# A change to a kernel

A Trainium2 kernel in Tile. Each change is traced through the code before it is run; then its result is given, and at the end why.

## The inputs

From the reference program:

~~~python
kernel_name = 'mk_adj_resnorm_d2_adj_128_4f014b'
~~~

The reference program's inputs, by name, type and shape:

~~~text
x: float32 [16, 1024, 128]
adj: float32 [16, 1024, 1024]
nodemask: float32 [16, 1024]
L0_gnn_weight: float32 [4, 128, 128]
L0_gnn_w_ih: float32 [4, 384, 128]
L0_gnn_w_hh: float32 [4, 384, 128]
L0_gnn_b_ih: float32 [4, 384]
L0_gnn_b_hh: float32 [4, 384]
L1_gnn_Wr1: float32 [128, 128]
L1_gnn_Wx1: float32 [128, 128]
L1_gnn_b1: float32 [128]
L1_gnn_g1: float32 [128]
L1_gnn_be1: float32 [128]
L1_gnn_Wr2: float32 [128, 128]
L1_gnn_Wx2: float32 [128, 128]
L1_gnn_b2: float32 [128]
L1_gnn_g2: float32 [128]
L1_gnn_be2: float32 [128]
L1_gnn_Wr3: float32 [128, 128]
L1_gnn_Wx3: float32 [128, 128]
L1_gnn_b3: float32 [128]
L1_gnn_g3: float32 [128]
L1_gnn_be3: float32 [128]
L1_gnn_Wl: float32 [384, 128]
L1_gnn_bl: float32 [128]
~~~

## The kernel

This version passes the check below. Parts that the changes do not touch are left out, as marked.

~~~python
from contextlib import ExitStack
import concourse.bass as bass
import concourse.tile as tile
from concourse import mybir
from concourse.masks import make_identity
# ... lines 6 to 15 stand in the diff
B = 16
N = 1024
C = 128
NB = N // P
HF = 512
L0 = 4
ROW = 141
# ... lines 23 to 28 stand in the diff
    return bass.AP(tensor=ap_row.tensor, offset=ap_row.offset, ap=[[0, P], [1, n]])
class Dilate:
    def __init__(self, ctx, tc, cst, adj, not_r):
        self.tc, self.nc, self.cst, self.adj, self.not_r = tc, tc.nc, cst, adj, not_r
        nc = self.nc
        pool = lambda name, **k: ctx.enter_context(tc.tile_pool(name=name, **k))
        self.one = pool("d_one", bufs=1)
        self.two = pool("d_two", bufs=2)
        self.small = pool("d_small", bufs=3)
        self.dram = pool("d_dram", bufs=1, space=DRAM)
        self.ps = pool("d_ps", bufs=1, space=PSUM)
        self.removed = [self.dram.tile([N, N], BF, name=f"rt{b}") for b in range(B)]
        self.coef = self.one.tile([B, ROW], F32, name="coef")
        nc.vector.memset(self.coef, 1.0)
        nc.vector.memset(self.coef[:, TAIL + 1:TAIL + 2], -1.0)
        nc.vector.memset(self.coef[:, TAIL + 2:TAIL + 3], -0.5)
        nc.vector.memset(self.coef[:, TAIL + 5:TAIL + 6], 2.0)
        self.stage = self.one.tile([P, B, ROW], BF, name="stage")
        for i, v in ((1, -8.5), (2, 1.0), (3, MAGIC), (4, -MAGIC), (5, 0.0)):
            nc.vector.memset(self.stage[:, :, TAIL + i:TAIL + i + 1], v)
        self.counts = self.one.tile([P, B, NB], F32, name="counts")
        self.free = {}
    def load(self, k, b):
        nc, n0 = self.nc, k * P
        a = self.two.tile([P, N], F32, name="d_a")
        nc.sync.dma_start(a, self.adj[b, n0:n0 + P, :])
        ns = self.one.tile([P, N], U8, name=f"ns{b}")
        self.free[b] = ns
        nc.gpsimd.tensor_scalar(ns[:, n0:], a[:, n0:], 0.0, None, op0=ALU.is_le)
        if k:
            rt = self.two.tile([P, N], BF, name="d_rt")
            nc.sync.dma_start(rt[:, :n0], self.removed[b][n0:n0 + P, :n0])
            nc.vector.scalar_tensor_tensor(ns[:, :n0], a[:, :n0], 0.0, rt[:, :n0],
                                           op0=ALU.is_le, op1=ALU.max)
        nc.vector.tensor_reduce(self.counts[:, b, :], ns.rearrange("p (k j) -> p k j", k=NB),
                                axis=AX.X, op=ALU.add)
        nc.gpsimd.tensor_scalar(self.stage[:, b, k:k + P], ns[:, n0:n0 + P], -1.0, 1.0,
                                op0=ALU.mult, op1=ALU.add)
    def start_chain(self, k):
        nc, st = self.nc, self.stage
# ... lines 69 to 80 left out
    def chain_step(self, k, t):
# ... lines 82 to 93 left out
        lo, hi = k + t + 1, k + P
# ... lines 95 to 103 left out
        col = S[:, t + 1:, k + t]
        nc.vector.scalar_tensor_tensor(col, r[:, :m], 0.0, col, op0=ALU.is_equal, op1=ALU.mult)
    def end_chain(self, k):
        nc = self.nc
        pt = self.ps.tile([P, 4, B], F32, name="d_tr")
        for i in range(4):
            nc.tensor.transpose(pt[:, i, :], self.par[:, :, i], self.cst["ident"][:B, :B])
# ... lines 111 to 119 left out
    def rank(self, k, b):
        nc, n0, row, ns = self.nc, k * P, self.row, self.free[b]
# ... lines 122 to 128 left out
        nc.scalar.activation(x, rk, AF.Identity, bias=row[:, 4, b:b + 1], scale=row[:, 0, b:b + 1])
        nc.scalar.activation(y, rk, AF.Identity, bias=row[:, 5, b:b + 1])
        nc.gpsimd.tensor_tensor(x, x, y, ALU.mult)
        return x
    def remove(self, k, b, x):
        nc, n0, row, ns = self.nc, k * P, self.row, self.free[b]
        nr = self.two.tile([P, N], BF, name="d_nr")
# ... lines 136 to 138 left out
        if later:
            pt = self.ps.tile([P, NB - 1, P], BF, name="d_tr")
            for i in range(later):
                c0 = n0 + (i + 1) * P
                nc.tensor.transpose(pt[:, i, :], nr[:, c0:c0 + P], self.cst["ident_b"])
            rt = self.two.tile([P, NB - 1, P], BF, name="d_rt2")
            nc.scalar.activation(rt[:, :later, :], pt[:, :later, :], AF.Copy, bias=1.0, scale=-1.0)
            nc.sync.dma_start(rows_of(self.removed[b][n0 + P:, n0:n0 + P]), rt[:, :later, :])
    def steps(self):
        for b in range(B):
            self.load(0, b)
            yield 3.0
        for k in range(NB):
            self.start_chain(k)
            for t in range(P):
                self.chain_step(k, t)
                yield 1.9
            self.end_chain(k)
            x = {}
            for i in range(B + 3):
                if i < B:
                    x[i] = self.rank(k, i)
                if 1 <= i <= B:
                    self.remove(k, i - 1, x.pop(i - 1))
                if i >= 3 and k + 1 < NB:
                    self.load(k + 1, i - 3)
                yield 5.0
class Gru:
    def __init__(self, ctx, tc, cst, x, adj, weight, w_ih, w_hh, b_ih, b_hh, summed):
        self.tc, self.nc, self.cst = tc, tc.nc, cst
        self.x, self.adj, self.summed = x, adj, summed
        nc = self.nc
        pool = lambda name, **k: ctx.enter_context(tc.tile_pool(name=name, **k))
# ... lines 172 to 177 stand in the diff
        nc.sync.dma_start(self.w, weight.rearrange("l c d -> c l d"))
        self.wi = self.one.tile([C, L0, 3, C], F32, name="gwi")
        self.wh = self.one.tile([C, L0, 3, C], F32, name="gwh")
        for src, dst in ((w_ih, self.wi), (w_hh, self.wh)):
            for l in range(L0):
                t = self.wk.tile([C, 3, C], F32, name="g_w_in")
                nc.sync.dma_start(t, src[l].rearrange("(g p) c -> p g c", p=C))
                pt = self.ps2.tile([P, 4, P], F32, name="g_hw")
                for g in range(3):
                    nc.tensor.transpose(pt[:, g, :], t[:, g, :], cst["ident"])
                nc.vector.tensor_copy(dst[:, l], pt[:, :3, :])
        self.bi = self.one.tile([C, L0 * 3], F32, name="gbi")
        self.bh = self.one.tile([C, L0 * 3], F32, name="gbh")
        for src, dst in ((b_ih, self.bi), (b_hh, self.bh)):
            t = self.wk.tile([L0 * 3, C], F32, name="g_b_in")
            nc.sync.dma_start(t, src.rearrange("l (g c) -> (l g) c", c=C))
            pt = self.ps2.tile([P, 4, P], F32, name="g_hw")
            nc.tensor.transpose(pt[:, 0, :L0 * 3], t, cst["ident"][:L0 * 3, :L0 * 3])
            nc.vector.tensor_copy(dst, pt[:, 0, :L0 * 3])
        self.bs = self.one.tile([C, L0 * 3], F32, name="gbs")
        nc.vector.tensor_add(self.bs, self.bi, self.bh)
    def load_x(self, b):
        xr = self.one.tile([P, NB, C], F32, name="g_x")
        self.nc.sync.dma_start(xr, rows_of(self.x[b]))
        return xr
    def load_adj(self, b, j):
        a = self.adjp.tile([P, N], F32, name="g_a")
        self.nc.sync.dma_start(a, self.adj[b, j * P:(j + 1) * P, :])
        return a
    def steps(self):
        nc, cst = self.nc, self.cst
        nxt = [self.load_adj(0, j) for j in range(NB)]
        for b in range(B):
            xr, adj = self.load_x(b), nxt
            nxt = []
            h = []
            for f in range(2):
                pt = self.ps2.tile([P, 4, P], F32, name="g_hw")
                for i in range(4):
                    nc.tensor.transpose(pt[:, i, :], xr[:, 4 * f + i, :], cst["ident"])
                ht = self.wk.tile([C, HF], F32, name="g_h", bufs=5)
                nc.scalar.copy(ht, pt.rearrange("p a b -> p (a b)"))
                h.append(ht)
            yield 3.0
            for l in range(L0):
                hw = []
                for f in range(2):
                    pt = self.ps2.tile([P, 4, C], F32, name="g_hw")
                    for i in range(4):
                        nc.tensor.matmul(pt[:, i, :], h[f][:, i * P:(i + 1) * P], self.w[:, l, :],
                                         start=True, stop=True)
                    ht = self.wk.tile([P, 4, C], F32, name="g_hws", bufs=3)
                    nc.scalar.copy(ht, pt)
                    hw.append(ht)
                yield 2.0
# ... lines 233 to 239 stand in the diff
                                         start=(j == 0), stop=(j == NB - 1))
                        if last:
                            nxt.append(self.load_adj(b + 1, j))
                    m = self.wk.tile([C, HF], F32, name="g_ms")
                    nc.scalar.copy(m, pm)
                    yield 7.0
                    gate = []
                    for g in range(2):
                        pg = self.ps3.tile([C, HF], F32, name="g_g")
                        nc.tensor.matmul(pg, self.wh[:, l, g, :], h[f], start=True, stop=False)
                        nc.tensor.matmul(pg, self.wi[:, l, g, :], m, start=False, stop=True)
                        s = self.wk.tile([C, HF], F32, name=f"g_s{g}")
                        nc.scalar.activation(s, pg, AF.Sigmoid, bias=self.bs[:, 3 * l + g:3 * l + g + 1])
                        gate.append(s)
                    r, z = gate
                    ph = self.ps3.tile([C, HF], F32, name="g_g")
                    nc.tensor.matmul(ph, self.wh[:, l, 2, :], h[f], start=True, stop=True)
                    px = self.ps3.tile([C, HF], F32, name="g_g")
                    nc.tensor.matmul(px, self.wi[:, l, 2, :], m, start=True, stop=True)
                    nc.vector.scalar_tensor_tensor(r, ph, self.bh[:, 3 * l + 2:3 * l + 3], r,
                                                   op0=ALU.add, op1=ALU.mult)
                    nc.vector.tensor_add(r, px, r)
                    nc.scalar.activation(r, r, AF.Tanh, bias=self.bi[:, 3 * l + 2:3 * l + 3])
                    hn = self.wk.tile([C, HF], F32, name="g_h", bufs=5)
                    nc.gpsimd.tensor_tensor(hn, h[f], r, ALU.subtract)
# ... lines 265 to 269 left out
            for f in range(2):
                pt = self.ps2.tile([P, 4, P], F32, name="g_hw")
                for i in range(4):
                    nc.tensor.transpose(pt[:, i, :], h[f][:, i * P:(i + 1) * P], cst["ident"])
                for i in range(4):
                    k = 4 * f + i
                    nc.vector.scalar_tensor_tensor(xr[:, k, :], pt[:, i, :], cst["mask"][:, k, b:b + 1],
                                                   xr[:, k, :], op0=ALU.mult, op1=ALU.add)
            nc.sync.dma_start(rows_of(self.summed[b]), xr)
            yield 3.0
def interleave(streams):
    live = [[g, total, 0.0] for g, total in streams]
    while live:
        s = min(live, key=lambda s: s[2] / s[1])
        try:
            s[2] += next(s[0])
        except StopIteration:
            live.remove(s)
class Norm:
    def __init__(self, nc, pool, eps):
        self.nc, self.pool, self.eps = nc, pool, eps
    def __call__(self, out, rows):
        nc = self.nc
        st = self.pool.tile([P, NB, 6], F32, name="ln_st")
        mv = self.pool.tile([P, NB, 2], F32, name="ln_mv")
        for k in range(NB):
            nc.vector.bn_stats(st[:, k, :], rows[:, k, :])
        for k in range(NB):
            nc.vector.bn_aggr(mv[:, k, :], st[:, k, :])
        rs = self.pool.tile([P, NB], F32, name="ln_rs")
        nc.scalar.activation(rs, mv[:, :, 1], AF.Sqrt, bias=self.eps)
        nc.vector.reciprocal(rs, rs)
# ... lines 302 to 308 stand in the diff
    one = pool("s_one", bufs=1)
    keep = pool("s_keep", bufs=1)
    wk = pool("s_wk", bufs=2)
    dram = pool("s_dram", bufs=1, space=DRAM)
    ps2 = pool("s_ps2", bufs=2, space=PSUM)
    wr = one.tile([C, 3, C], F32, name="wr")
    wx = one.tile([C, 3, C], F32, name="wx")
    wl = one.tile([C, 3, C], F32, name="wl")
    for i in range(3):
        nc.sync.dma_start(wr[:, i, :], W[2 * i])
        nc.sync.dma_start(wx[:, i, :], W[2 * i + 1])
    nc.sync.dma_start(wl, Wl.rearrange("(k c) e -> c k e", c=C))
    blb = one.tile([P, C], F32, name="blb")
    nc.sync.dma_start(blb, bcast_row(bl, C))
    vr = one.tile([9, C], F32, name="vr")
    for i, v in enumerate(vec):
        nc.sync.dma_start(vr[i:i + 1, :], v.rearrange("(o c) -> o c", o=1))
    vt = one.tile([C, 9], F32, name="vt")
    pv = ps2.tile([P, 4, P], F32, name="s_tr")
    nc.tensor.transpose(pv[:, 0, :9], vr, ident[:9, :9])
    nc.vector.tensor_copy(vt, pv[:, 0, :9])
    ones = one.tile([P, P], F32, name="ones")
    nc.vector.memset(ones, 1.0)
    eps = one.tile([P, 1], F32, name="eps")
# ... lines 333 to 338 left out
    def transposed(src, n, evac):
        pt = ps2.tile([P, 4, P], F32, name="s_tr")
        for i in range(4):
            nc.tensor.transpose(pt[:, i, :], src(i), ident)
        dst = wk.tile([P, 4, P], F32, name=n, bufs=3)
        evac(dst, pt)
        return dst
    def sage(l, b, rows, ht, at, rd, mf, stats, psa, pso):
# ... lines 347 to 352 left out
        for f in range(2):
# ... lines 354 to 361 left out
            bias = vt[:, 3 * l:3 * l + 1]
# ... lines 363 to 397 left out
    with ExitStack() as c1:
        atp = pool("a_at", c1, bufs=3)
        nrp = pool("a_nr", c1, bufs=3)
        ld = pool("a_ld", c1, bufs=2)
        pse = pool("a_pse", c1, bufs=2, space=PSUM)
        psa = pool("a_psa", c1, bufs=1, space=PSUM)
        pso = pool("a_pso", c1, bufs=2, space=PSUM)
        stats = one.tile([C, 2 * B, 6], F32, name="bn_st0")
        for b in range(B):
            s = ld.tile([P, NB, C], F32, name="a_s")
            nc.sync.dma_start(s, rows_of(summed[b]))
            nr = []
            for f in range(2):
                t = nrp.tile([P, 4, N], BF, name="a_nr")
                nc.sync.dma_start(t, rows_of(not_r[b][f * HF:(f + 1) * HF, :]))
                nr.append(t)
            norm(s, s)
            nc.sync.dma_start(rows_of(x1[b]), s)
            ht = [transposed(lambda i: s[:, 4 * f + i, :], "s_t4",
                             lambda d, p: nc.scalar.copy(d, p)).rearrange("p a b -> p (a b)")
                  for f in range(2)]
            rows = [s[:, 4 * f:4 * f + 4, :] for f in range(2)]
            at4 = [atp.tile([P, 4, N], F32, name="a_at") for _ in range(2)]
            at = [at4[j // 4][:, j % 4, :] for j in range(NB)]
# ... lines 422 to 427 stand in the diff
                    for i in range(4):
                        j = 4 * f + i
                        nc.tensor.transpose(pe[:, i, :], a[:, j * P:(j + 1) * P], ident)
                    nc.vector.tensor_mul(at4[f][:, :, k * P:(k + 1) * P], pe,
                                         nr[f][:, :, k * P:(k + 1) * P])
            rd = wk.tile([P, N], F32, name="s_rd", bufs=1)
            for f in range(2):
                pd = pso.tile([P, HF], F32, name="s_o")
                for j in range(NB):
                    nc.tensor.matmul(pd, ones, at[j][:, f * HF:(f + 1) * HF],
                                     start=(j == 0), stop=(j == NB - 1))
                nc.vector.tensor_scalar(rd[:, f * HF:(f + 1) * HF], pd, 1.0, None, op0=ALU.max)
            nc.vector.reciprocal(rd, rd)
            nc.sync.dma_start(rdeg[b], rd[0:1, :])
            for f in range(2):
                nc.sync.dma_start(adj_t[b][4 * f:4 * f + 4].rearrange("k p n -> p k n"), at4[f])
            mf = row_tile("s_mf", mask[b])
            sage(0, b, rows, ht, at, rd, mf, stats, psa, pso)
        affine = batch_norm(0, stats)
    acc_pool = pool("s_acc", bufs=1)
    acc = [None] * B
    def project(l, b, ht, pp):
        for f in range(2):
            po = pp.tile([C, HF], F32, name="s_p")
# ... lines 452 to 458 left out
    with ExitStack() as c2:
# ... lines 460 to 463 left out
        for l in (1, 2):
            stats = one.tile([C, 2 * B, 6], F32, name=f"bn_st{l}")
            for b in range(B):
# ... lines 467 to 471 left out
                rd = row_tile("s_rd", rdeg[b])
                mf = row_tile("s_mf", mask[b])
                ht = normed(b)
                rows = [transposed(lambda i: ht[f][:, i * P:(i + 1) * P], "s_t4",
# ... lines 476 to 479 left out
    with ExitStack() as c3:
        ld = pool("c_ld", c3, bufs=2)
        psp = pool("c_psp", c3, bufs=2, space=PSUM)
        for b in range(B):
            s = ld.tile([P, NB, C], F32, name="c_x")
            nc.sync.dma_start(s, rows_of(x1[b]))
            ht = normed(b)
            project(2, b, ht, psp)
            for f in range(2):
                pt = ps2.tile([P, 4, P], F32, name="s_tr")
                for i in range(4):
                    nc.tensor.transpose(pt[:, i, :], acc[b][f][:, i * P:(i + 1) * P], ident)
                for i in range(4):
                    k = 4 * f + i
                    m = cst["mask"][:, k, b:b + 1]
                    y = wk.tile([P, C], F32, name="c_y")
                    nc.vector.scalar_tensor_tensor(y, pt[:, i, :], m, blb, op0=ALU.mult, op1=ALU.add)
                    nc.vector.scalar_tensor_tensor(s[:, k, :], y, m, s[:, k, :],
                                                   op0=ALU.mult, op1=ALU.add)
            norm(s, s)
            nc.sync.dma_start(rows_of(out[b]), s)
def make_consts(tc, one, wk, ps, nodemask):
    nc = tc.nc
    ident = one.tile([P, P], F32, name="ident")
    make_identity(nc, ident)
    ident_b = one.tile([P, P], BF, name="ident_b")
    nc.vector.tensor_copy(ident_b, ident)
    one_col = one.tile([P, 1], BF, name="one_col")
    nc.vector.memset(one_col, 1.0)
    nm = wk.tile([B, N], F32, name="nm_in")
    nc.sync.dma_start(nm, nodemask)
    pm = ps.tile([P, NB, B], F32, name="nm_ps")
    for k in range(NB):
        nc.tensor.transpose(pm[:, k, :], nm[:, k * P:(k + 1) * P], ident[:B, :B])
    mask = one.tile([P, NB, B], F32, name="mask")
    nc.vector.tensor_copy(mask, pm)
    t = wk.tile([P, NB, B], F32, name="nm_t")
    nc.vector.tensor_scalar(t, mask, 0.0, 4106.0, op0=ALU.is_equal, op1=ALU.mult)
# ... lines 518 to 536 stand in the diff
        with ExitStack() as c:
            gru = Gru(c, tc, cst, x, adj, weight, w_ih, w_hh, b_ih, b_hh, summed)
            dil = Dilate(c, tc, cst, adj, not_r)
            c.enter_context(tc.manual_schedule(engines={mybir.EngineType.DVE}))
# ... lines 541 to 546 stand in the diff
        + ["L1_gnn_Wl", "L1_gnn_bl"])
def kernel(**inputs):
    import numpy as _np
    import concourse.bacc as _bacc
    from concourse.bass_utils import run_bass_kernel_spmd as _run
    nc = _bacc.Bacc("TRN2", target_bir_lowering=False, num_devices=1)
    arrays, ap = {}, {}
    for name in _INS:
        a = _np.ascontiguousarray(inputs[name])
        arrays[f"in_{name}_dram"] = a
        ap[name] = nc.dram_tensor(f"in_{name}_dram", a.shape, mybir.dt.from_np(a.dtype),
                                  kind="ExternalInput").ap()
    out = nc.dram_tensor("out_0_dram", (B, N, C), F32, kind="ExternalOutput").ap()
    with tile.TileContext(nc) as tc:
        kernel_body(
            tc, ap["x"], ap["adj"], ap["nodemask"],
            *[ap[f"L0_gnn_{n}"] for n in ("weight", "w_ih", "w_hh", "b_ih", "b_hh")],
            W=[ap[f"L1_gnn_{n}{i}"] for i in (1, 2, 3) for n in ("Wr", "Wx")],
            vec=[ap[f"L1_gnn_{n}{i}"] for i in (1, 2, 3) for n in ("b", "g", "be")],
            Wl=ap["L1_gnn_Wl"], bl=ap["L1_gnn_bl"], out=out)
    r = _run(nc, [arrays], core_ids=[0])
    return r.results[0]["out_0_dram"]
~~~

## The check

Each version is built for the chip and then run in the instruction-level simulator with its race detector on. The run must end, and the outputs must be finite and agree with the reference within bounds. A version can fail by a data race, a semaphore race, a deadlock, NaN or inf, wrong values, a read of memory that it has not written, or a refusal by the build. The simulator fills memory that was never written with NaN and refuses most reads of bytes that still belong to an earlier tile. Tile gives a tile its slot at its first write; tiles of one tag take their slots in the order in which the code first writes them, while other ready work may be reordered; a deadlock over slots is found when the kernel is built.

## Change 1, to the kernel above

~~~diff
--- before.py
+++ after.py
@@ -6,10 +6,14 @@
 from concourse._compat import with_exitstack
 F32 = mybir.dt.float32
 BF = mybir.dt.bfloat16
+F16 = mybir.dt.float16
+FR = mybir.dt.float32r
+I32 = mybir.dt.int32
 U8 = mybir.dt.uint8
 AF = mybir.ActivationFunctionType
 ALU = mybir.AluOpType
 AX = mybir.AxisListType
+ET = mybir.EngineType
 PSUM = bass.MemoryType.PSUM
 DRAM = bass.MemoryType.DRAM
 P = 128
@@ -23,6 +27,7 @@
 TAIL = 135
 RKW = 144
 MAGIC = 8388608.0
+HALVES = 4194304.0
 def rows_of(ap):
     return ap.rearrange("(k p) c -> p k c", p=P)
 def bcast_row(ap_row, n):
@@ -172,6 +177,7 @@
         self.one = pool("g_one", bufs=1)
         self.adjp = pool("g_adj", bufs=10)
         self.wk = pool("g_wk", bufs=2)
+        self.ps1 = pool("g_ps1", bufs=1, space=PSUM)
         self.ps2 = pool("g_ps2", bufs=2, space=PSUM)
         self.ps3 = pool("g_ps3", bufs=3, space=PSUM)
         self.w = self.one.tile([C, L0, C], F32, name="gw")
@@ -233,7 +239,7 @@
                 new = []
                 for f in range(2):
                     cols = slice(f * HF, (f + 1) * HF)
-                    pm = self.ps2.tile([C, HF], F32, name="g_m")
+                    pm = self.ps1.tile([C, HF], F32, name="g_m")
                     last = l == L0 - 1 and f == 1 and b + 1 < B
                     for j in range(NB):
                         nc.tensor.matmul(pm, hw[j // 4][:, j % 4, :], adj[j][:, cols],
@@ -302,7 +308,7 @@
         for k in range(NB):
             nc.vector.tensor_scalar(out[:, k, :], rows[:, k, :], mv[:, k, 0:1], rs[:, k:k + 1],
                                     op0=ALU.subtract, op1=ALU.mult)
-def sage_layers(ctx, tc, cst, adj, mask, not_r, summed, x1, W, vec, Wl, bl, out):
+def sage_layers(ctx, tc, cst, adj, mask, not_r, summed, x1, W, vec, Wl, bl, out, bad=None):
     nc = tc.nc
     ident = cst["ident"]
     pool = lambda name, c=ctx, **k: c.enter_context(tc.tile_pool(name=name, **k))
@@ -422,6 +428,11 @@
             for k in range(NB):
                 a = ld.tile([P, N], F32, name="a_a")
                 nc.sync.dma_start(a, adj[b, k * P:(k + 1) * P, :])
+                if bad is not None:
+                    junk = ld.tile([P, N], F16, name="a_junk", bufs=1)
+                    c = B // FixPoint.G * NB + b * NB + k
+                    nc.vector.scalar_tensor_tensor(junk, a, 0.0, a, op0=ALU.is_gt, op1=ALU.not_equal,
+                                                   accum_out=bad[:, c:c + 1])
                 nc.vector.scalar_tensor_tensor(a, a, 0.0, nr[k // 4][:, k % 4, :], op0=ALU.max, op1=ALU.mult)
                 for f in range(2):
                     pe = pse.tile([P, 4, P], F32, name="a_pe")
@@ -518,19 +529,418 @@
     first = one.tile([P, NB, B], BF, name="first")
     nc.vector.tensor_scalar(first, t, -10.0, None, op0=ALU.add)
     return {"ident": ident, "ident_b": ident_b, "one_col": one_col, "mask": mask, "first": first}
-@with_exitstack
-def kernel_body(ctx: ExitStack, tc: tile.TileContext, x, adj, nodemask,
-                            weight, w_ih, w_hh, b_ih, b_hh, W, vec, Wl, bl, out):
+class FixPoint:
+    G = 4
+    LOTS = 6
+    def __init__(self, ctx, tc, cst, adj, not_r, bad):
+        self.tc, self.nc, self.cst, self.adj, self.not_r, self.bad = tc, tc.nc, cst, adj, not_r, bad
+        nc, G = self.nc, self.G
+        pool = lambda name, **k: ctx.enter_context(tc.tile_pool(name=name, **k))
+        self.one = pool("f_one", bufs=1)
+        self.two = pool("f_two", bufs=1)
+        self.rows = pool("f_rows", bufs=self.LOTS)
+        self.wide = pool("f_wide", bufs=3)
+        self.rts = pool("f_rts", bufs=4)
+        self.small = pool("f_small", bufs=2)
+        self.ps = pool("f_ps", bufs=1, space=PSUM)
+        tri = self.one.tile([P, P], F32, name="f_tri32")
+        nc.vector.memset(tri, 1.0)
+        nc.gpsimd.affine_select(tri, tri, pattern=[[1, P]], compare_op=ALU.is_ge, fill=0.0,
+                                base=0, channel_multiplier=-1)
+        self.tri = self.one.tile([P, P], BF, name="f_tri")
+        nc.vector.tensor_copy(self.tri, tri)
+        self.first = self.one.tile([P, NB, B], F32, name="f_first")
+        nc.vector.tensor_scalar(self.first, cst["mask"], 0.0, -8192.0, op0=ALU.is_equal, op1=ALU.mult)
+        self.zero = self.one.tile([P, 1], F32, name="f_zero")
+        nc.vector.memset(self.zero, 0.0)
+        self.const = self.one.tile([P, 3, G], F32, name="f_const")
+        for i, v in enumerate((0.0, 1.0, HALVES)):
+            nc.vector.memset(self.const[:, i, :], v)
+        self.todo = [(k, b0) for b0 in range(0, B, G) for k in range(NB)]
+        self.loaded = {}
+        self.left = {}
+    def load(self, c):
+        nc, i, g = self.nc, c // self.G, c % self.G
+        if i >= len(self.todo):
+            return
+        k, b0 = self.todo[i]
+        a = self.rows.tile([P, N], F32, name="f_a")
+        nc.sync.dma_start(a, self.adj[b0 + g, k * P:(k + 1) * P, :])
+        self.loaded[i, g] = a
+    def params(self, num):
+        nc, G = self.nc, self.G
+        q = self.small.tile([P, 4, G], F32, name="f_q")
+        t = self.small.tile([P, 2, G], F32, name="f_t")
+        zero, one, halves = (self.const[:, i, :] for i in range(3))
+        stt = nc.vector.scalar_tensor_tensor
+        stt(t[:, 0, :], num, 0.25 + 2.0 ** -14, halves, op0=ALU.mult, op1=ALU.add)
+        stt(q[:, 0, :], num, 10.5, one, op0=ALU.is_gt, op1=ALU.mult)
+        stt(t[:, 1, :], t[:, 0, :], HALVES, q[:, 0, :], op0=ALU.subtract, op1=ALU.mult)
+        stt(q[:, 1, :], t[:, 1, :], -3.0, zero, op0=ALU.mult, op1=ALU.add)
+        stt(q[:, 2, :], num, 1.5, t[:, 1, :], op0=ALU.is_le, op1=ALU.max)
+        return q
+    def read_back(self, i, g):
+        if i >= len(self.todo) or not self.todo[i][0]:
+            return
+        k, b0 = self.todo[i]
+        rt = self.rts.tile([P, NB - 1, P], BF, name="f_rt")
+        self.nc.sync.dma_start(rt[:, :k, :], self.not_r[b0 + g, :k * P, k * P:k * P + P]
+                               .rearrange("(j p) n -> p j n", p=P))
+        self.left[i, g] = rt
+    def turn(self, i, g):
+        k = self.todo[i][0]
+        if k:
+            rt = self.left.pop((i, g))
+            pt = self.ps.tile([P, NB, P], BF, name="f_tr")
+            for j in range(k):
+                self.nc.tensor.transpose(pt[:, j, :], rt[:, j, :], self.cst["ident_b"])
+            self.pt = pt
+    def count(self, i, g, a, rank):
+        nc = self.nc
+        k, b0 = self.todo[i]
+        if k:
+            nc.vector.tensor_mul(a[:, :k * P], a[:, :k * P], self.pt[:, :k, :].rearrange("p k n -> p (k n)"))
+        start = self.first[:, k, b0 + g:b0 + g + 1]
+        nc.vector.tensor_copy(rank[:, g, 0:1], start)
+        nc.vector.tensor_tensor_scan(rank[:, g, 1:N + 1], self.zero.to_broadcast([P, N]), a,
+                                     start, op0=ALU.add, op1=ALU.add)
+    def steps(self):
+        nc, G = self.nc, self.G
+        for c in range(self.LOTS):
+            self.load(c)
+        end = None
+        for i, (k, b0) in enumerate(self.todo):
+            n0 = k * P
+            diag = slice(n0, n0 + P)
+            after = slice(n0 + 1, n0 + 1 + P)
+            a = [self.loaded.pop((i, g)) for g in range(G // 2)]
+            rank = self.two.tile([P, G, N + 2], F16, name="f_rank")
+            if end:
+                end(2)
+                self.read_back(i, 1)
+                end(3)
+            a += [self.loaded.pop((i, g)) for g in range(G // 2, G)]
+            yield
+            if end:
+                end(4)
+                self.read_back(i, 2)
+                self.read_back(i, 3)
+            yield
+            self.turn(i, 0)
+            self.count(i, 0, a[0], rank)
+            yield
+            self.turn(i, 1)
+            yield
+            self.count(i, 1, a[1], rank)
+            yield
+            self.turn(i, 2)
+            self.count(i, 2, a[2], rank)
+            yield
+            low = self.small.tile([P, G, P], BF, name="f_low")
+            for g in range(G):
+                nc.gpsimd.affine_select(low[:, g, :], a[g][:, diag], pattern=[[-1, P]],
+                                        compare_op=ALU.is_gt, fill=0.0, base=0, channel_multiplier=1)
+            yield
+            self.turn(i, 3)
+            self.count(i, 3, a[3], rank)
+            yield
+            pt = self.ps.tile([P, G, P], BF, name="f_pd")
+            for g in range(G):
+                nc.tensor.transpose(pt[:, g, :], low[:, g, :], self.cst["ident_b"])
+            yield
+            yield
+            q = self.params(rank[:, :, N])
+            u = self.diag_u(rank[:, :, after], q)
+            yield
+            both = self.small.tile([P, G, P], BF, name="f_both")
+            for g in range(G):
+                nc.vector.tensor_mul(both[:, g, :], a[g][:, diag], pt[:, g, :])
+            yield
+            x = self.removed(u, q, both)
+            yield
+            yield
+            rd = self.small.tile([P, G, P], F16, name="f_rd")
+            pd, num = self.less(x, rank)
+            q = self.params(num)
+            nc.vector.tensor_sub(rd, rank[:, :, after], pd)
+            u = self.diag_u(rd, q)
+            yield
+            yield
+            x = self.removed(u, q, both)
+            yield
+            pd, num = self.less(x, rank)
+            q = self.params(num)
+            if k + 1 < NB:
+                dn = self.small.tile([P, G], F32, name="f_dn")
+                nc.vector.tensor_mul(dn, pd[:, :, P - 1], q[:, 0, :])
+                nc.vector.tensor_sub(q[:, 3, :], q[:, 1, :], dn)
+            nc.vector.tensor_sub(rank[:, :, after], rank[:, :, after], pd)
+            us = {}
+            self.wide_u(k, 0, us, rank, q)
+            self.wide_u(k, 1, us, rank, q)
+            yield
+            s = self.small.tile([P, G, P], BF, name="f_s")
+            def end(g, i=i, k=k, b0=b0, n0=n0, diag=diag, us=us, q=q, a=a, s=s, x=x, both=both):
+                if g == G:
+                    nc.gpsimd.tensor_tensor(s, s, x, ALU.add)
+                    junk = self.small.tile([P, G, P], F16, name="f_ud")
+                    nc.vector.scalar_tensor_tensor(junk, s, 1.0, both, op0=ALU.mult, op1=ALU.not_equal,
+                                                   accum_out=self.bad[:, i:i + 1])
+                    return
+                nr = self.wide.tile([P, N], BF, name="f_nr")
+                nc.vector.scalar_tensor_tensor(nr, us[g], q[:, 2, g:g + 1], a[g],
+                                               op0=ALU.not_equal, op1=ALU.is_ge)
+                nc.sync.dma_start(self.not_r[b0 + g, n0:n0 + P, :], nr)
+                self.load(G * i + g + self.LOTS)
+                nc.gpsimd.tensor_tensor(s[:, g, :], nr[:, diag], both[:, g, :], ALU.mult)
+            end(0)
+            self.wide_u(k, 2, us, rank, q)
+            self.wide_u(k, 3, us, rank, q)
+            yield
+            self.read_back(i + 1, 0)
+            end(1)
+            yield
+        for g in range(2, G + 1):
+            end(g)
+    def diag_u(self, rd, q):
+        u = self.small.tile([P, self.G, P], F16, name="f_ud")
+        for g in range(self.G):
+            self.nc.scalar.activation(u[:, g, :], rd[:, g, :], AF.Abs, bias=q[:, 1, g:g + 1],
+                                      scale=q[:, 0, g:g + 1])
+        return u
+    def removed(self, u, q, both):
+        x = self.small.tile([P, self.G, P], BF, name="f_x")
+        for g in range(self.G):
+            self.nc.vector.scalar_tensor_tensor(x[:, g, :], u[:, g, :], q[:, 2, g:g + 1], both[:, g, :],
+                                                op0=ALU.is_equal, op1=ALU.mult)
+        return x
+    def less(self, x, rank):
+        pd = self.ps.tile([P, self.G, P], F32, name="f_pd")
+        for g in range(self.G):
+            self.nc.tensor.matmul(pd[:, g, :], x[:, g, :], self.tri, start=True, stop=True)
+        num = self.small.tile([P, self.G], F32, name="f_num")
+        self.nc.vector.tensor_sub(num, rank[:, :, N], pd[:, :, P - 1])
+        return pd, num
+    def wide_u(self, k, g, us, rank, q):
+        nc, n1 = self.nc, k * P + P
+        u = self.wide.tile([P, N], F16, name="f_u")
+        nc.scalar.activation(u[:, :n1], rank[:, g, 1:1 + n1], AF.Abs,
+                             bias=q[:, 1, g:g + 1], scale=q[:, 0, g:g + 1])
+        if k + 1 < NB:
+            nc.scalar.activation(u[:, n1:], rank[:, g, 1 + n1:N + 1], AF.Abs,
+                                 bias=q[:, 3, g:g + 1], scale=q[:, 0, g:g + 1])
+        us[g] = u
+class Gated:
+    def __init__(self, ctx, tc, cst, x, adj, weight, w_ih, w_hh, b_ih, b_hh, summed):
+        self.tc, self.nc, self.cst = tc, tc.nc, cst
+        self.x, self.adj, self.summed = x, adj, summed
+        nc = self.nc
+        pool = lambda name, **k: ctx.enter_context(tc.tile_pool(name=name, **k))
+        self.one = pool("h_one", bufs=1)
+        self.adjp = pool("h_adj", bufs=NB)
+        self.wk = pool("h_wk", bufs=2)
+        self.ps1 = pool("h_ps1", bufs=1, space=PSUM)
+        self.ps3 = pool("h_ps3", bufs=3, space=PSUM)
+        self.wi = self.one.tile([C, L0, 3, C], F32, name="h_wi")
+        self.wh = self.one.tile([C, L0, 3, C], F32, name="h_wh")
+        self.bi = self.one.tile([C, L0 * 3], F32, name="h_bi")
+        self.bh = self.one.tile([C, L0 * 3], F32, name="h_bh")
+        self.bs = self.one.tile([C, L0 * 3], F32, name="h_bs")
+        self.prepare(weight, w_ih, w_hh, b_ih, b_hh)
+    def prepare(self, weight, w_ih, w_hh, b_ih, b_hh):
+        nc, ident = self.nc, self.cst["ident"]
+        tr = lambda: self.ps1.tile([P, 4, P], F32, name="h_tr")
+        for l in range(L0):
+            w = self.wk.tile([C, 1, C], F32, name="h_w")
+            nc.sync.dma_start(w[:, 0, :], weight[l])
+            pt = tr()
+            nc.tensor.transpose(pt[:, 0, :], w[:, 0, :], ident)
+            wt = self.wk.tile([C, C], F32, name="h_wt")
+            nc.vector.tensor_copy(wt, pt[:, 0, :])
+            for src, dst in ((w_ih, self.wi), (w_hh, self.wh)):
+                t = self.wk.tile([C, 3, C], F32, name="h_w_in")
+                nc.sync.dma_start(t, src[l].rearrange("(g p) c -> p g c", p=C))
+                pt = tr()
+                for g in range(3):
+                    nc.tensor.transpose(pt[:, g, :], t[:, g, :], ident)
+                nc.vector.tensor_copy(dst[:, l], pt[:, :3, :])
+            pt = tr()
+            nc.tensor.matmul(pt[:, :3, :], wt, self.wi[:, l], start=True, stop=True)
+            nc.vector.tensor_copy(self.wi[:, l], pt[:, :3, :])
+        for src, dst in ((b_ih, self.bi), (b_hh, self.bh)):
+            t = self.wk.tile([L0 * 3, C], F32, name="h_b_in")
+            nc.sync.dma_start(t, src.rearrange("l (g c) -> (l g) c", c=C))
+            pt = tr()
+            nc.tensor.transpose(pt[:, 0, :L0 * 3], t, ident[:L0 * 3, :L0 * 3])
+            nc.vector.tensor_copy(dst, pt[:, 0, :L0 * 3])
+        nc.vector.tensor_add(self.bs, self.bi, self.bh)
+    def stream(self, s):
+        return self.Stream(self, s)
+    class Stream:
+        def __init__(self, top, s):
+            self.top, self.s, self.nc, self.b = top, s, top.nc, s
+            self.hi = top.wk.tile([P, NB, C], FR, name=f"h_hi{s}", bufs=1)
+            self.lo = top.wk.tile([P, NB, C], FR, name=f"h_lo{s}", bufs=1)
+            self.ht = top.wk.tile([C, N], F32, name=f"h_h{s}", bufs=1)
+            self.adj, self.x = [None] * NB, {}
+        def load_adj(self, b, j):
+            if b < B:
+                self.adj[j] = self.top.adjp.tile([P, N], FR, name=f"h_a{self.s}")
+                self.nc.gpsimd.dma_start(self.adj[j], self.top.adj[b, j * P:(j + 1) * P, :])
+        def load_x(self, b):
+            if b < B:
+                self.x[b] = self.top.wk.tile([P, NB, C], F32, name="h_x", bufs=3)
+                self.nc.sync.dma_start(self.x[b], rows_of(self.top.x[b]))
+        def split(self, f, src, whole):
+            nc = self.nc
+            rows = slice(4 * f, 4 * f + 4)
+            nc.scalar.copy(self.hi[:, rows, :], src)
+            if whole is not src:
+                nc.scalar.copy(whole, src)
+            nc.gpsimd.tensor_tensor(self.lo[:, rows, :], whole, self.hi[:, rows, :].bitcast(F32), ALU.subtract)
+        def turn(self, f):
+            pt = self.top.ps1.tile([P, 4, P], F32, name="h_tr")
+            for i in range(4):
+                k = 4 * f + i
+                self.nc.tensor.transpose(pt[:, i, :], self.ht[:, k * P:(k + 1) * P], self.top.cst["ident"])
+            return pt
+        def next_layer(self, f):
+            self.split(f, self.turn(f), self.top.wk.tile([P, 4, P], F32, name="h_w"))
+        def begin(self, f):
+            nc = self.nc
+            x = self.x[self.b]
+            pt = self.top.ps1.tile([P, 4, P], F32, name="h_tr")
+            for i in range(4):
+                nc.tensor.transpose(pt[:, i, :], x[:, 4 * f + i, :], self.top.cst["ident"])
+            nc.scalar.copy(self.ht[:, f * HF:(f + 1) * HF], pt.rearrange("p a b -> p (a b)"))
+        def begin_rows(self):
+            x = self.x[self.b]
+            for f in range(2):
+                rows = slice(4 * f, 4 * f + 4)
+                self.split(f, x[:, rows, :], x[:, rows, :])
+        def finish(self, f):
+            nc, b = self.nc, self.b
+            x, mask = self.x[b], self.top.cst["mask"]
+            pt = self.turn(f)
+            y = self.top.wk.tile([P, 4, P], F32, name="h_w")
+            for i in range(4):
+                nc.scalar.activation(y[:, i, :], pt[:, i, :], AF.Copy, scale=mask[:, 4 * f + i, b:b + 1])
+            rows = slice(4 * f, 4 * f + 4)
+            nc.gpsimd.tensor_tensor(x[:, rows, :], x[:, rows, :], y, ALU.add)
+            if f == 1:
+                nc.sync.dma_start(rows_of(self.top.summed[b]), self.x.pop(b))
+    def layer(self, st, l, aside):
+        nc, wk, ps1 = self.nc, self.wk, self.ps1
+        half = [slice(f * HF, (f + 1) * HF) for f in range(2)]
+        pm = [ps1.tile([C, HF], F32, name=f"h_m{f}") for f in range(2)]
+        n = 0
+        for part in (st.hi, st.lo):
+            for j in range(NB):
+                if j % 4 == 0:
+                    aside(n)
+                    n += 1
+                for f in range(2):
+                    nc.tensor.matmul(pm[f], part[:, j, :], st.adj[j][:, half[f]],
+                                     start=(j == 0 and part is st.hi), stop=(j == NB - 1 and part is st.lo))
+        aside(4)
+        ms = []
+        for f in range(2):
+            m = wk.tile([C, HF], F32, name="h_ms")
+            nc.scalar.copy(m, pm[f])
+            ms.append(m)
+        bias = lambda t, g: t[:, 3 * l + g:3 * l + g + 1]
+        w = lambda t, g: t[:, l, g, :]
+        def gate(*mm):
+            pg = self.ps3.tile([C, HF], F32, name="h_g")
+            for i, (lhs, rhs) in enumerate(mm):
+                nc.tensor.matmul(pg, lhs, rhs, start=(i == 0), stop=(i == len(mm) - 1))
+            return pg
+        for f in range(2):
+            h, m = st.ht[:, half[f]], ms[f]
+            r = wk.tile([C, HF], F32, name="h_r")
+            z = wk.tile([C, HF], F32, name="h_z")
+            zh = wk.tile([C, HF], F32, name="h_zh")
+            pr = gate((w(self.wh, 0), h), (w(self.wi, 0), m))
+            nc.scalar.activation(r, pr, AF.Sigmoid, bias=bias(self.bs, 0))
+            ph = gate((w(self.wh, 2), h))
+            nc.vector.scalar_tensor_tensor(r, ph, bias(self.bh, 2), r, op0=ALU.add, op1=ALU.mult)
+            px = gate((w(self.wi, 2), m))
+            nc.vector.tensor_add(r, px, r)
+            nc.scalar.activation(r, r, AF.Tanh, bias=bias(self.bi, 2))
+            aside(5 if f == 0 else 7)
+            pz = gate((w(self.wh, 1), h), (w(self.wi, 1), m))
+            nc.scalar.activation(z, pz, AF.Sigmoid, bias=bias(self.bs, 1))
+            nc.gpsimd.tensor_tensor(zh, z, h, ALU.mult)
+            nc.vector.scalar_tensor_tensor(r, z, 1.0, r, op0=ALU.subtract, op1=ALU.mult)
+            nc.gpsimd.tensor_tensor(h, zh, r, ALU.subtract)
+            aside(6 if f == 0 else 8)
+    def run(self, steps):
+        streams = [self.stream(s) for s in range(2)]
+        for st in streams:
+            for j in range(NB):
+                st.load_adj(st.b, j)
+            st.load_x(st.b)
+        first = streams[0]
+        first.begin_rows()
+        for f in range(2):
+            first.begin(f)
+        for b0 in range(0, B, 2):
+            for l in range(L0):
+                for s in range(2):
+                    st, ot = streams[s], streams[1 - s]
+                    self.layer(st, l, self.beside(ot, l, s, b0, steps))
+        last = streams[1]
+        for f in range(2):
+            last.finish(f)
+        for _ in steps:
+            pass
+    def beside(self, ot, l, s, b0, steps):
+        before = l if s == 0 else l + 1
+        if before in (0, L0):
+            old = not (s == 0 and b0 == 0)
+            new = not (s == 1 and b0 + 2 >= B)
+            jobs = {5: [], 6: [], 7: [], 8: []}
+            nxt = ot.b + 2 if old else ot.b
+            def begin_rows():
+                ot.b = nxt
+                ot.begin_rows()
+                ot.begin(0)
+            if old:
+                jobs[5].append(lambda: ot.finish(0))
+                jobs[6].append(lambda: ot.finish(1))
+                for j in range(NB):
+                    jobs.setdefault(j // 2, []).append(lambda j=j: ot.load_adj(nxt, j))
+            if new:
+                jobs[7].append(begin_rows)
+                jobs[8].append(lambda: ot.begin(1))
+        else:
+            jobs = {5: [lambda: ot.next_layer(0)], 6: [lambda: ot.next_layer(1)]}
+            if before == L0 - 1:
+                jobs[8] = [lambda: ot.load_x(ot.b + 2)]
+        def aside(n):
+            next(steps, None)
+            for job in jobs.get(n, ()):
+                job()
+            if n == 8:
+                next(steps, None)
+        return aside
+def flagged(tc, one, bad):
     nc = tc.nc
-    flagp = ctx.enter_context(tc.tile_pool(name="flagp", bufs=1))
-    ft = flagp.tile([1, 1], mybir.dt.int32, name="flag")
-    nc.vector.memset(ft, 1)
-    flag = nc.values_load(ft[0:1, 0:1], min_val=0, max_val=1, skip_runtime_bounds_check_because="flag")
-    with tc.If(flag > 0), ExitStack() as ctx:
-        one = ctx.enter_context(tc.tile_pool(name="consts", bufs=1))
+    with tc.tile_pool(name="l_wk", bufs=1) as wk, tc.tile_pool(name="l_ps", bufs=1, space=PSUM) as ps:
+        t = wk.tile([P, 1], F32, name="l_max")
+        nc.vector.tensor_reduce(t, bad, axis=AX.X, op=ALU.max)
+        nc.vector.tensor_scalar(t, t, 0.0, None, op0=ALU.not_equal)
+        col = wk.tile([P, 1], F32, name="l_col")
+        nc.vector.memset(col, 1.0)
+        pt = ps.tile([P, 1], F32, name="l_sum")
+        nc.tensor.matmul(pt[:1], t, col, start=True, stop=True)
+        f = one.tile([1, 1], I32, name="l_flag")
+        nc.vector.tensor_scalar(f, pt[:1], 0.5, None, op0=ALU.is_gt)
+    return nc.values_load(f[0:1, 0:1], min_val=0, max_val=1,
+                          skip_runtime_bounds_check_because="0 or 1 by is_gt")
+def general(tc, cst, x, adj, nodemask, weight, w_ih, w_hh, b_ih, b_hh, W, vec, Wl, bl, out):
+    with ExitStack() as ctx:
         dram = ctx.enter_context(tc.tile_pool(name="dram", bufs=1, space=DRAM))
-        with tc.tile_pool(name="c_wk", bufs=1) as wk, tc.tile_pool(name="c_ps", bufs=1, space=PSUM) as ps:
-            cst = make_consts(tc, one, wk, ps, nodemask)
         not_r = [dram.tile([N, N], BF, name=f"nr{b}") for b in range(B)]
         summed = [dram.tile([N, C], F32, name=f"sum{b}") for b in range(B)]
         x1 = [dram.tile([N, C], F32, name=f"x1_{b}") for b in range(B)]
@@ -541,6 +951,28 @@
             interleave([(dil.steps(), 16 * 3.0 + NB * (P * 1.9 + (B + 3) * 5.0)),
                         (gru.steps(), B * (6.0 + L0 * 26.0))])
         sage_layers(ctx, tc, cst, adj, nodemask, not_r, summed, x1, W, vec, Wl, bl, out)
+@with_exitstack
+def kernel_body(ctx: ExitStack, tc: tile.TileContext, x, adj, nodemask,
+                            weight, w_ih, w_hh, b_ih, b_hh, W, vec, Wl, bl, out):
+    nc = tc.nc
+    one = ctx.enter_context(tc.tile_pool(name="consts", bufs=1))
+    with tc.tile_pool(name="c_wk", bufs=1) as wk, tc.tile_pool(name="c_ps", bufs=1, space=PSUM) as ps:
+        cst = make_consts(tc, one, wk, ps, nodemask)
+    bad = one.tile([P, B // FixPoint.G * NB + B * NB], F32, name="bad")
+    with ExitStack() as ctx:
+        dram = ctx.enter_context(tc.tile_pool(name="e_dram", bufs=1, space=DRAM))
+        not_r = dram.tile([B, N, N], BF, name="e_nr")
+        summed = [dram.tile([N, C], F32, name=f"e_sum{b}") for b in range(B)]
+        x1 = [dram.tile([N, C], F32, name=f"e_x1_{b}") for b in range(B)]
+        with ExitStack() as c:
+            gru = Gated(c, tc, cst, x, adj, weight, w_ih, w_hh, b_ih, b_hh, summed)
+            fix = FixPoint(c, tc, cst, adj, not_r, bad)
+            c.enter_context(tc.manual_schedule(engines={ET.PE, ET.DVE, ET.Activation, ET.Pool, ET.SP}))
+            gru.run(fix.steps())
+        sage_layers(ctx, tc, cst, adj, nodemask, [not_r[b] for b in range(B)], summed, x1, W, vec,
+                    Wl, bl, out, bad)
+    with tc.If(flagged(tc, one, bad) > 0):
+        general(tc, cst, x, adj, nodemask, weight, w_ih, w_hh, b_ih, b_hh, W, vec, Wl, bl, out)
 _INS = (["x", "adj", "nodemask"]
         + [f"L0_gnn_{n}" for n in ("weight", "w_ih", "w_hh", "b_ih", "b_hh")]
         + [f"L1_gnn_{n}{i}" for i in (1, 2, 3) for n in ("Wr", "Wx", "b", "g", "be")]
~~~

### Trace

1. The diff in order.
   - New dtype names, `ET` and `HALVES`.
   - `Gru`: tag `g_m` moves from a 2-buffer PSUM pool to a 1-buffer one.
   - `sage_layers`: argument `bad`, and tag `a_junk` (F16, 2048 bytes) with `accum_out` into column `B // G * NB + b * NB + k`.
   - `FixPoint`: pools `f_*`, PSUM tags `f_tr` and `f_pd`, DRAM `not_r`, columns `bad[:, i]`.
   - `Gated`: pools `h_*`, PSUM tags `h_tr`, `h_m0`, `h_m1`, `h_g`, two streams, and `h_x` with `bufs=3`.
   - `flagged`, then `general` under `tc.If`, and a `kernel_body` that puts PE, DVE, Activation, Pool and SP under `manual_schedule`.

2. PSUM. `Gated` has `h_tr`, `h_m0`, `h_m1` (3 banks) and `h_g` x3, which makes 6. `f_tr` is 8·128·2 = 2048 bytes, one bank. `f_pd` is at most 4·128·4 = 2048 bytes, one bank. The total is 8, and the Trainium skill's PSUM page gives 8. In `general`, `g_m` gives a bank back. This closes.

3. SBUF in the fast phase, bytes per partition.
   - `h_one`: 12288 + 192 = 12480. `h_adj`: 2·8·4096 = 65536.
   - `h_wk`: `h_w` 4096, `h_wt` 1024, `h_w_in` 3072, `h_b_in` 1024, hi/lo 16384, `h_h` 8192, `h_x` 12288, `h_ms` 4096, r/z/zh 12288. Sum 62464.
   - `f_one` 1376, `f_two` 8224, `f_rows` 24576, `f_wide` 12288, `f_rts` 7168, `f_small` 2·6304 = 12608.
   - Constants with `bad` and `l_flag`: 2240.

   The total is 208960. The Trainium skill's SBUF page leaves about 208 KiB. It fits by about 3,900.

4. Operands. `load_adj` casts F32 to float32r in a DMA issued from `nc.gpsimd`, and the skill's DMA page allows a cast only there. No Pool instruction touches PSUM: `split` subtracts SBUF `whole` and `hi`, and `finish` adds SBUF `y`. `tensor_sub(rank, rank, pd)` has one PSUM input. Nothing is refused here on the printed lines.

5. Are `bad` and `q[:, 3, :]` written before they are read? `end(4)` writes columns 0..31, one per entry of `todo`, and the last comes from the loop after the for. `sage_layers` writes 32 + b·8 + k, up to 159. `for _ in steps: pass` exhausts the generator. `q[:, 3, :]` is read only under `k + 1 < NB`, the same condition that writes it. Closed.

6. `f_rows` has 6 slots. Loads 0..5 come first. `end(0)` of block 0 issues load 6 after `nr` has read a0; `end(1)` issues 7, `end(2)` 8, `end(3)` 9. Block 1 needs loads 4..7, all issued before they are popped. Middle and last blocks follow the same offsets, and `load` returns past `todo`. Every new load follows the last reader of the slot it takes.

7. `f_u` has 3 slots. us0 and us1 are written, `end(0)` reads us0, then us2 takes the third slot and us3 takes us0's. In the next block, `end(1)`, `end(2)` and `end(3)` have already run before new us tiles. `f_q`: the third q stays live through the next block's `end(3)`, before the first new `params`. `f_pd`: the transposed `low` is read by `both` before `less` writes, and each `pd` is read before the next. No cycle appears.

8. DRAM `not_r`: `read_back(i+1, 0)` follows `end(0)`; `read_back(i, 1)` follows the previous `end(1)`; g = 2 and 3 follow `end(2)` to `end(4)`. Each read comes after its rows' store in code, so Tile sees the dependency.

9. `h_adj`: jobs 0..3 reload the other stream's tiles during this stream's layer, after all its matmuls have been issued. The Pool queue waits on PE work already earlier in code. Closed.

10. `h_x`, `bufs=3`: do four tiles ever live at once? Run `run` with b0 = 0.
   - Start: `st.load_x(st.b)` twice, so x0 and x1 hold two slots.
   - (l=2, s=1): `before = l + 1` = 3 = L0-1, `ot` is stream 0, and `jobs[8]` loads x2. Third slot.
   - (l=3, s=0): `before = l` = 3, `ot` is stream 1, and `jobs[8]` loads x3. Fourth tile.
   - (l=3, s=1): `before` = 4, `ot` is stream 0. Only now do jobs 5 and 6 run `finish(0)` and `finish(1)`, which read x0, add into it and store it with `nc.sync.dma_start(rows_of(self.top.summed[b]), self.x.pop(b))`.

   x1 is finished later still, at (b0=2, l=0, s=0).

11. Can some slot come free before x3's load? x0's last reader is the store to `summed[0]`, x1's is the store to `summed[1]`, and x2 has just been loaded and is first read at (l=3, s=1) job 7. At x3's first write all three slots are held. The write is `self.nc.sync.dma_start(self.x[b], ...)` on SP. The store that would free x0 is also on `nc.sync`, one layer later.

12. Might the scheduler move the store in front of the load? The list `engines={ET.PE, ET.DVE, ET.Activation, ET.Pool, ET.SP}` includes SP, so its order is as written. The load of x3 waits for x0's release, and the release waits for the store behind it in the same SP stream. That is a closed cycle. It depends on no data and no timing.

13. Does the other stream order rescue it? Swapping which tile is freed first changes nothing, since four `load_x` calls precede any `finish`. `h_x` has the explicit `bufs=3`, and no other line releases a tile.

14. Weighing. Space, banks, `FixPoint` slots and the `bad` columns hold on the printed lines. The `h_x` cycle is met on every schedule in the first pair of graphs, while the build assigns slots, so before any simulated value or race can matter. The forecast is a deadlock over the slots of `h_x`, found by the build.

Verdict before the run: it deadlocks (chance of passing: 5 in 100).

### Result

The version deadlocked.

~~~text
DeadlockException: Deadlock detected!
Tile h_x_1513 (needed by I-1514, InstDMACopy from kernel.py::793) is waiting for a slot of tag 'h_x' (without tag= or offset=, a tile's tag is its name) of pool 'h_wk' (bufs=3); all of that tag's slots are held by h_x_1345, h_x_309, h_x_327.
Tile f_nr_1756 (needed by I-1757, InstTensorScalarPtr from kernel.py::691) is waiting for a slot of tag 'f_nr' (without tag= or offset=, a tile's tag is its name) of pool 'f_wide' (bufs=3); all of that tag's slots are held by f_nr_1719, f_nr_1739, f_nr_1748.
If the tiles on a line above must be live at the same time, raise bufs= for their tag or give some of them another tag.
  line 992, in kernel: with tile.TileContext(nc) as tc:
~~~

## Trying a fix

Steps 10 to 12 found this: h_x_1513 is x3; h_x_309, h_x_327 and h_x_1345 are x0, x1 and x2. The f_nr_1756 line follows, because its holders' stores queue behind I-1514 on SP. Each load must follow the other stream's finish; a fourth buffer exceeds step 3's margin.

~~~diff
--- before.py
+++ after.py
@@ -909,4 +909,5 @@
                 jobs[5].append(lambda: ot.finish(0))
                 jobs[6].append(lambda: ot.finish(1))
+                jobs[0] = [lambda: ot.load_x(nxt)]
                 for j in range(NB):
                     jobs.setdefault(j // 2, []).append(lambda j=j: ot.load_adj(nxt, j))
@@ -916,6 +917,4 @@
         else:
             jobs = {5: [lambda: ot.next_layer(0)], 6: [lambda: ot.next_layer(1)]}
-            if before == L0 - 1:
-                jobs[8] = [lambda: ot.load_x(ot.b + 2)]
         def aside(n):
             next(steps, None)
~~~

x2 now loads at (l=3, s=1) job 0 beside x0 and x1; jobs 5 and 6 finish x0. x3 loads at (b0=2, l=0, s=0) job 0 beside x1 and x2, with x0's store already earlier on SP. At most three tiles live, each loaded before job 7 reads it, and `load_x` still returns at B. Space is unchanged. The remaining risk is a fault in the untested layers or the conditional block that the deadlock hid. Chance of passing: 82 in 100.

The patched version passed the check.

The pass confirms that three `h_x` slots suffice once both loads move. It does not prove that step 3's total is exact. The patch cures the fault for the check, though it was not run on a chip. It gives up some lead of the x prefetch. "Each load must follow the other stream's finish" is too wide: x2 takes the free third slot and follows no `finish`. The run showed no other fault, but its result does not tell whether the block under `tc.If` was executed, so it does not clear the code of `general`.

## Why change 1 failed

The deciding rule is slots against written order: a tile's first write waits for a free slot, so the store that frees one must not stand behind that write in an engine order that is kept as written, nor depend on work that does. It comes from the check's rule on slots, the code and the message. Before the change, `Gru` loaded `g_x` for one graph at a time, after the previous graph's store, and the manual schedule listed only DVE.

On a chip. The build stops while the instructions are being ordered, so no program exists and nothing reaches a chip.

The trace in hindsight. Steps 10 to 12 decided it and hold. Step 12 took from the name `manual_schedule` that listed engines keep written order; the message and the passing run fit that but do not state it. Step 7 followed `f_u`, `f_q` and `f_pd` but not `f_nr`, which the message also lists; the patched version leaves `f_nr` alone and passes, so that line was a consequence. The patched version keeps the pools and buffer counts of steps 2 and 3, which shows that this layout builds, not that each sum is exact. The trace named no second fault, and the run showed none.

To carry over. When loads are prefetched for two alternating streams from one shared tag under a manual schedule, count the tiles first written and not yet released before each releasing store against the tag's buffers. Where the count exceeds them, check whether that store sits behind the waiting load on the same engine, or depends on work that waits for that load.
